# A change to a kernel

A Trainium2 kernel in Tile for eight cores. Each change is traced through the code before it is run; then its result is given, and at the end why.

## The inputs

From the reference program:

~~~python
kernel_name = 'mk_prb_d1_jaxref_r4_2d5e0e'
~~~

The reference program's inputs, by name, type and shape, before any split over the cores:

~~~text
L0_attn_x: bfloat16 [2, 2048, 512]
L0_attn_Wq: bfloat16 [16, 32, 32]
L0_attn_Wdkv: bfloat16 [16, 128, 32]
L0_attn_Wuk: bfloat16 [16, 128, 32]
L0_attn_Wuv: bfloat16 [16, 128, 32]
L0_attn_ln_g: bfloat16 [16, 128]
L0_attn_ln_b: bfloat16 [16, 128]
L0_attn_Wo_h: bfloat16 [16, 32, 32]
L0_attn_Wo: bfloat16 [512, 512]
L0_attn_bo: bfloat16 [512]
L0_ffn_gate_w: bfloat16 [512, 8]
L0_ffn_gate_b: bfloat16 [8]
L0_ffn_expert_w: bfloat16 [8, 512, 512]
L0_ffn_expert_b: bfloat16 [8, 512]
~~~

## The kernel

This version passes the check below. Lines that stand in the diff are not repeated here, as marked.

~~~python
import math
import concourse.bass as bass
from concourse import mybir
F32 = mybir.dt.float32
BF = mybir.dt.bfloat16
AF = mybir.ActivationFunctionType
ALU = mybir.AluOpType
AX = mybir.AxisListType
ET = mybir.EngineType
RG = [list(range(8))]
EPS = 1e-5
def input_shard_spec():
    hd = ("core_a", "core_b")
    return {
        "L0_attn_x": ("hbm", None, None),
        "L0_attn_Wq": (hd, None, None),
        "L0_attn_Wdkv": (hd, None, None),
        "L0_attn_Wuk": (hd, None, None),
        "L0_attn_Wuv": (hd, None, None),
        "L0_attn_ln_g": (hd, None),
        "L0_attn_ln_b": (hd, None),
        "L0_attn_Wo_h": (hd, None, None),
    }
def kernel(tc, ins, outs):
    from contextlib import ExitStack
    with ExitStack() as ctx:
        _body(ctx, tc, ins, outs)
def _body(ctx, tc, ins, outs):
    nc = tc.nc
    x = ins["L0_attn_x"]
    out = outs[0]
    const = ctx.enter_context(tc.sbuf_pool(name="const", bufs=1))
    work = ctx.enter_context(tc.sbuf_pool(name="work", bufs=3))
    pp = ctx.enter_context(tc.sbuf_pool(name="pp", bufs=8))
# ... lines 35 to 40 stand in the diff
        (eng or nc.sync).dma_start(
            out=xb[c][:, n0:n1, :],
            in_=x[0, 512 * c + 128 * n0 : 512 * c + 128 * n1, :].rearrange("(n p) d -> p n d", p=128),
        )
    def wload(name, pat, shape, eng=None):
        t = const.tile(shape, BF, name=name)
        (eng or nc.sync).dma_start(out=t[:], in_=pat)
        return t
    load_xb(0, nc.sync, 0, 2)
    load_xb(0, nc.scalar, 2, 4)
    wd = wload("wd", ins["L0_attn_Wdkv"][:, :, :].rearrange("h l d -> l h d"), [128, 4, 32])
    g4 = wload("g4", ins["L0_attn_ln_g"][:, :], [4, 128])
    wuk = wload("wuk", ins["L0_attn_Wuk"][:, :, :].rearrange("h l d -> l h d"), [128, 4, 32])
    wq = wload("wq", ins["L0_attn_Wq"][:, :, :].rearrange("h i j -> (h i) j"), [128, 32])
    wuv = wload("wuv", ins["L0_attn_Wuv"][:, :, :].rearrange("h l d -> l h d"), [128, 4, 32], nc.scalar)
    woh = wload("woh", ins["L0_attn_Wo_h"][:, :, :].rearrange("h i j -> (h i) j"), [128, 32], nc.scalar)
    b4 = wload("b4", ins["L0_attn_ln_b"][:, :], [4, 128], nc.scalar)
    load_xb(1)
    gw = wload("gw", ins["L0_ffn_gate_w"][:, :].rearrange("(k p) e -> p k e", p=128), [128, 4, 8])
    gb = wload("gb", ins["L0_ffn_gate_b"][:].partition_broadcast(128), [128, 8])
    we = [None] * 8
    be = [None] * 8
    ew = ins["L0_ffn_expert_w"]
    def load_we(e):
        we[e] = wload(f"we{e}", ew[e, :, :].rearrange("(k p) o -> p k o", p=128), [128, 4, 512])
        be[e] = wload(f"be{e}", ins["L0_ffn_expert_b"][e, :].partition_broadcast(128), [128, 512])
    load_we(0)
    bo = wload("bo", ins["L0_attn_bo"][:].partition_broadcast(128), [128, 512])
    load_we(1)
    load_we(2)
    load_xb(2)
    load_we(3)
    wo = wload("wo", ins["L0_attn_Wo"][:, :].rearrange("(n p) f -> p n f", p=128), [128, 4, 512])
    load_we(4)
    load_we(5)
# ... lines 76 to 84 stand in the diff
        out=ident[:], in_=ident[:], compare_op=ALU.not_equal, fill=1.0, base=0,
        pattern=[[-1, 128]], channel_multiplier=1,
# ... lines 87 to 94 stand in the diff
    nc.vector.memset(bm4[:], 0.0)
    for h in range(4):
        nc.vector.memset(bm[32 * h : 32 * h + 32, 32 * h : 32 * h + 32], 1.0)
# ... lines 98 to 108 stand in the diff
    xn = const.tile([128, 16, 128], BF, name="xn")
    kk = const.tile([128, 16, 4, 32], BF, name="kk")
    pr = const.tile([128, 2048], BF, name="pr")
    snd = [const.tile([128, 8, 128], BF, name=f"snd{e}") for e in range(4)]
# ... lines 113 to 122 stand in the diff
        nc.vector.bn_aggr(mv[:, n, :], st[:])
    def st_rsq(n0, n1):
        nc.scalar.activation(rl[:, n0:n1], mv[:, n0:n1, 1], AF.Ln, bias=epst[:])
        nc.scalar.activation(rr[:, n0:n1], rl[:, n0:n1], AF.Exp, scale=-0.5)
    def st_xn(n0, n1):
        for n in range(n0, n1):
            nc.vector.tensor_scalar(
                xn[:, n, :], xb[n // 4][:, n % 4, bass.ds(gsel * 128, 128)], mv[:, n, 0:1], rr[:, n : n + 1],
                ALU.subtract, ALU.mult,
            )
    def st_B(n0, n1, bank, cp=None):
# ... lines 134 to 150 stand in the diff
        for n in range(n0, n1):
            nc.tensor.matmul(
# ... lines 153 to 171 stand in the diff
        for n in range(n0, n1):
            nc.tensor.transpose(
# ... lines 174 to 180 stand in the diff
            nc.tensor.matmul(
# ... lines 182 to 252 stand in the diff
            q0 = 256 * u + (128 if (j == u and i == 1) else 0)
            n = 256 * (u + 1) - q0
            for h in range(4):
                hs = slice(32 * h, 32 * h + 32)
                nc.tensor.matmul(
                    (sa, sb)[h // 2][:, h % 2, 256 * i : 256 * i + n],
                    kT[hs, 128 * kt : 128 * kt + 128], qT[hs, q0 : q0 + n],
                    start=True, stop=True, tile_position=(32 * h, 0),
                )
    def exps(u, j, sa, sb):
        W = 512 if j < u else 384
        P = []
        for s_ in (sa, sb):
            t = pp.tile([128, 2, 512], BF, name="P", tag="P")
            nc.scalar.activation(t[:, :, 0:W], s_[:, :, 0:W], AF.Exp)
            if j == u:
                v = t[:].rearrange("p h (i c) -> p h i c", i=2)[:, :, :, 0:128]
                nc.gpsimd.affine_select(
                    out=v, in_=v, pattern=[[0, 2], [0, 2], [1, 128]], compare_op=ALU.is_ge, fill=0.0,
                    base=0, channel_multiplier=-1,
                )
            P.append(t)
        return P
    groups = [(u, j) for u in range(8) for j in [u] + list(range(u))]
    G = len(groups)
# ... lines 278 to 375 stand in the diff
    woT = const.tile([128, 4, 512], BF, name="woT")
    def prep_wo(k, bank):
# ... lines 378 to 402 stand in the diff
            for h in range(4):
                for qb in range(2):
                    if j == u and i == 1:
                        if qb == 0:
                            continue
                        c0 = 256
                    else:
                        c0 = 256 * i + 128 * qb
                    nc.tensor.matmul(
                        acc[:, qb, h, :], P_[h // 2][:, h % 2, c0 : c0 + 128], V[:, kt, h, :],
                        start=(first and i == 0 and h == 0 and qb == 0), stop=(j == u - 1 or u == 0),
                        skip_group_check=True,
                    )
# ... lines 416 to 422 stand in the diff
            o[:], av[:, :, 0:32], rd[:].unsqueeze(2).broadcast_to([128, 8, 32]), ALU.mult
        )
        fo[u] = o
    def finish_T(u, bank):
        t = bank.bitcast(BF)
        of = fo[u][:].rearrange("p (b h) e -> p b (h e)", b=2)
# ... lines 429 to 435 stand in the diff
    def exchange(e):
        with tc.collective(replica_groups=RG, shared_outs=[rcv[e][:]], sems=1) as cc:
            (sem,) = cc.sems
            inc = cc.remote_dma_broadcast_einops(
                rcv[e][:], snd[e][:].rearrange("p s q -> p (s q)"), remote_sem=sem,
                rearrange="R p (S q) -> S p R q",
            )
            cc.wait_inc(sem, inc, acquire=[rcv[e][:]])
    def outproj(e, bank):
        rv = rcv[e][:].rearrange("p (g b) q -> p g b q", b=2)
        for g in range(4):
            nc.tensor.matmul(
# ... lines 448 to 454 stand in the diff
            inc = cc.remote_dma_broadcast_einops(
                evr[e][:], res[e][:], remote_sem=sem, repeat="R p f -> S p R f"
            )
            cc.wait_inc(sem, inc, acquire=[evr[e][:]])
        for b in range(2):
            nc.sync.dma_start(
# ... lines 461 to 507 stand in the diff
    for u in range(7):
# ... lines 509 to 559 stand in the diff
~~~

## The check

Each version is built for the chip and then run in the instruction-level simulator with its race detector on. The run must end, and the outputs must be finite and agree with the reference within bounds. A version can fail by a data race, a semaphore race, a deadlock, NaN or inf, wrong values, a read of memory that it has not written, or a refusal by the build. The simulator fills memory that was never written with NaN and refuses most reads of bytes that still belong to an earlier tile. Tile gives a tile its slot at its first write; tiles of one tag take their slots in the order in which the code first writes them, while other ready work may be reordered; a deadlock over slots is found when the kernel is built. The race detector takes semaphore waits and drains, with what follows from them, as order. Queue order serves between TensorE's matmuls and transposes, except in the row-tile case below; on another engine it does not order a compute instruction's write after an earlier compute instruction's read, whatever the distance. It also counts as data races, when nothing orders them, two engines on one PSUM bank and 32-partition quadrant, reads included; two matmuls from different row tiles of one tiling mode into one bank and quadrant; and two Pool instructions in which different Q7 cores both read or both write the same 16 partitions, the cores being counted from each operand's start partition. A wait on an engine's compute instruction covers its earlier compute instructions. Most reads of SBUF or PSUM bytes last written under another tensor's name are refused, padding included.

## Change 1, to the kernel above

~~~diff
--- before.py
+++ after.py
@@ -35,6 +35,9 @@
     ps_sc = ctx.enter_context(tc.psum_pool(name="ps_sc", bufs=3))
     ps_acc = ctx.enter_context(tc.psum_pool(name="ps_acc", bufs=1))
     ps_f = ctx.enter_context(tc.psum_pool(name="ps_f", bufs=1))
+    pid = nc.partition_id()
+    bsel = pid % 2
+    gsel = pid // 2
     nc.scalar.preload_act_table_set("natural_log_exp_and_others")
     xb = [const.tile([128, 4, 512], BF, name=f"xb{c}") for c in range(4)]
     def load_xb(c, eng=None, n0=0, n1=4):
@@ -76,9 +79,7 @@
     load_we(6)
     load_we(7)
     load_xb(3)
-    pid = nc.partition_id()
-    bsel = pid % 2
-    gsel = pid // 2
+    ctx.enter_context(tc.manual_schedule(engines={ET.PE, ET.Activation, ET.DVE, ET.Pool}))
     ident = const.tile([128, 128], BF, name="ident")
     nc.gpsimd.memset(ident[:], 0.0)
     nc.gpsimd.affine_select(
@@ -87,8 +88,6 @@
     )
     epst = const.tile([128, 1], F32, name="epst")
     nc.vector.memset(epst[:], EPS)
-    cen = const.tile([128, 128], BF, name="cen")
-    nc.vector.tensor_scalar(cen[:], ident[:], 1.0, -1.0 / 128, ALU.mult, ALU.add)
     bm = const.tile([128, 128], BF, name="bm")
     nc.vector.memset(bm[:], 0.0)
     bm4 = const.tile([128, 4], BF, name="bm4")
@@ -98,11 +97,12 @@
         nc.vector.memset(bm4[32 * h : 32 * h + 32, h : h + 1], 1.0)
     ones = const.tile([128, 128], BF, name="ones")
     nc.vector.memset(ones[:], 1.0)
+    cen = const.tile([128, 128], BF, name="cen")
+    nc.vector.tensor_scalar(cen[:], ident[:], 1.0, -1.0 / 128, ALU.mult, ALU.add)
     xnT = const.tile([128, 2048], BF, name="xnT")
     kT = const.tile([128, 2048], BF, name="kT")
     qT = const.tile([128, 2048], BF, name="qT")
     V = const.tile([128, 16, 4, 33], BF, name="V")
-    nc.gpsimd.memset(V[:, :, :, 32:33], 1.0)
     mv = const.tile([128, 16, 2], F32, name="mv")
     rr = const.tile([128, 16], F32, name="rr")
     rl = const.tile([128, 16], F32, name="rl")
@@ -113,10 +113,14 @@
     rcv = [const.tile([128, 8, 128], BF, name=f"rcv{e}") for e in range(4)]
     res = [const.tile([128, 512], BF, name=f"res{e}") for e in range(4)]
     evr = [const.tile([128, 8, 512], BF, name=f"evr{e}") for e in range(4)]
-    for e in range(4):
-        nc.gpsimd.memset(snd[e][:], 0.0)
     def scratch():
         return ps_sc.tile([128, 2, 512], F32, name="sc", tag="sc")
+    def sF():
+        return ps_f.tile([128, 512], F32, name="ft", tag="ft")[:]
+    def sA():
+        return ps_acc.tile([128, 512], F32, name="acc", tag="acc")[:]
+    def sS():
+        return scratch()[:, 0, :]
     def st_stats(n):
         st = work.tile([128, 6], F32, name="st")
         nc.vector.bn_stats(st[:], xb[n // 4][:, n % 4, :])
@@ -134,17 +138,17 @@
         t = bank.bitcast(BF)
         for n in range(n0, n1):
             nc.tensor.transpose(t[:, 128 * (n - n0) : 128 * (n - n0) + 128], xn[:, n, :], ident[:])
-        (cp or nc.vector.tensor_copy)(xnT[:, 128 * n0 : 128 * n1], t[:, 0 : 128 * (n1 - n0)])
+        return lambda: (cp or nc.vector.tensor_copy)(xnT[:, 128 * n0 : 128 * n1], t[:, 0 : 128 * (n1 - n0)])
     def st_C1(n0, n1, bank):
         cs = slice(128 * n0, 128 * n1)
         t = bank[:, 0 : 128 * (n1 - n0)]
         nc.tensor.matmul(t, Gb[:], xnT[:, cs], start=True, stop=True)
-        nc.vector.tensor_tensor(pr[:, cs], t, xnT[:, cs], ALU.mult)
+        return lambda: nc.vector.tensor_tensor(pr[:, cs], t, xnT[:, cs], ALU.mult)
     def st_C2(n0, n1, bank, cp=None):
         cs = slice(128 * n0, 128 * n1)
         t = bank[:, 0 : 128 * (n1 - n0)]
         nc.tensor.matmul(t, Qb[:], xnT[:, cs], start=True, stop=True)
-        (cp or nc.vector.tensor_copy)(qT[:, cs], t)
+        return lambda: (cp or nc.vector.tensor_copy)(qT[:, cs], t)
     vcs = {}
     def st_D(n0, n1, bank):
         m = 4 * (n1 - n0)
@@ -153,19 +157,25 @@
                 bank[:, 4 * (n - n0) : 4 * (n - n0) + 4], pr[:, 128 * n : 128 * n + 128], bm4[:],
                 start=True, stop=True,
             )
-        vc = work.tile([128, 16], F32, name="vc")
-        nc.vector.tensor_scalar(vc[:, 0:m], bank[:, 0:m], 0.0, EPS, ALU.max, ALU.add)
-        vcs[n0] = vc
-    def st_rk(n0, n1, eng=None):
+        def post():
+            vc = work.tile([128, 16], F32, name="vc")
+            nc.vector.tensor_scalar(vc[:, 0:m], bank[:, 0:m], 0.0, EPS, ALU.max, ALU.add)
+            vcs[n0] = vc
+        return post
+    rks = {}
+    def st_rk(n0, n1):
         m = 4 * (n1 - n0)
         vl = work.tile([128, 16], F32, name="vl")
         rk = work.tile([128, 16], F32, name="rk")
         nc.scalar.activation(vl[:, 0:m], vcs[n0][:, 0:m], AF.Ln)
         nc.scalar.activation(rk[:, 0:m], vl[:, 0:m], AF.Exp, scale=-0.5)
-        (eng or nc.gpsimd).tensor_tensor(
+        rks[n0] = rk
+    def st_kk(n0, n1, eng):
+        m = 4 * (n1 - n0)
+        eng.tensor_tensor(
             kk[:, n0:n1, :, :].rearrange("p n h d -> p (n h) d"),
             xn[:, n0:n1, :].rearrange("p n (h d) -> p (n h) d", h=4),
-            rk[:, 0:m].unsqueeze(2).broadcast_to([128, m, 32]), ALU.mult,
+            rks[n0][:, 0:m].unsqueeze(2).broadcast_to([128, m, 32]), ALU.mult,
         )
     def st_E(n0, n1, bank, cp=None):
         t = bank.bitcast(BF)
@@ -174,7 +184,7 @@
                 t[:, 128 * (n - n0) : 128 * (n - n0) + 128],
                 kk[:, n, :, :].rearrange("p h d -> p (h d)"), ident[:],
             )
-        (cp or nc.vector.tensor_copy)(kT[:, 128 * n0 : 128 * n1], t[:, 0 : 128 * (n1 - n0)])
+        return lambda: (cp or nc.vector.tensor_copy)(kT[:, 128 * n0 : 128 * n1], t[:, 0 : 128 * (n1 - n0)])
     def st_F(n0, n1, bank):
         m = n1 - n0
         for n in range(n0, n1):
@@ -182,71 +192,12 @@
                 bank[:, 128 * (n - n0) : 128 * (n - n0) + 128], kT[:, 128 * n : 128 * n + 128], Nb[:],
                 start=True, stop=True,
             )
-        nc.vector.tensor_tensor(
+        return lambda: nc.vector.tensor_tensor(
             V[:, n0:n1, :, 0:32],
             bank[:, 0 : 128 * m].rearrange("p (n h e) -> p n h e", n=m, h=4),
             cv[:].rearrange("p (h e) -> p h e", h=4).unsqueeze(1).broadcast_to([128, m, 4, 32]),
             ALU.add,
         )
-    for n in (0, 1):
-        st_stats(n)
-    st_rsq(0, 2)
-    st_xn(0, 2)
-    p = scratch()
-    nc.tensor.matmul(p[:, 0, 0:128], cen[:], wd[:].rearrange("p h d -> p (h d)"), start=True, stop=True)
-    wc = const.tile([128, 128], BF, name="wc")
-    nc.scalar.copy(wc[:], p[:, 0, 0:128])
-    p2 = scratch()
-    nc.tensor.matmul(p2[:, 0, 0:4], g4[:], ident[0:4, 0:4], start=True, stop=True)
-    nc.tensor.matmul(p2[:, 0, 4:8], b4[:], ident[0:4, 0:4], start=True, stop=True)
-    gbT = const.tile([128, 8], BF, name="gbT")
-    nc.scalar.copy(gbT[:], p2[:, 0, 0:8])
-    def masked(lhsT, rhs, name, scale=1.0):
-        q = scratch()
-        nc.tensor.matmul(q[:, 0, 0:128], lhsT, rhs, start=True, stop=True)
-        t = const.tile([128, 128], BF, name=name)
-        nc.vector.scalar_tensor_tensor(t[:], q[:, 0, 0:128], scale, bm[:], ALU.mult, ALU.mult)
-        return t
-    Gb = masked(wc[:], wc[:], "Gb", 1.0 / 128)
-    wcg = const.tile([128, 4, 32], BF, name="wcg")
-    nc.vector.tensor_tensor(
-        wcg[:], wc[:].rearrange("p (h d) -> p h d", h=4),
-        gbT[:, 0:4].unsqueeze(2).broadcast_to([128, 4, 32]), ALU.mult,
-    )
-    wcgf = wcg[:].rearrange("p h d -> p (h d)")
-    def blk(src, name):
-        t = const.tile([128, 4, 32], BF, name=name)
-        nc.gpsimd.tensor_tensor(
-            t[:], src[:].unsqueeze(1).broadcast_to([128, 4, 32]),
-            bm[:].rearrange("p (h d) -> p h d", h=4), ALU.mult,
-        )
-        return t[:].rearrange("p h d -> p (h d)")
-    wq_b = blk(wq, "wq_b")
-    woh_b = blk(woh, "woh_b")
-    def transp(src, name):
-        q = scratch()
-        qb = q[:, 0, :].bitcast(BF)
-        nc.tensor.transpose(qb[:, 0:128], src, ident[:])
-        t = const.tile([128, 128], BF, name=name)
-        nc.scalar.copy(t[:], qb[:, 0:128])
-        return t
-    s = scratch()
-    st_B(0, 2, s[:, 0, :])
-    wqT = transp(wq_b, "wqT")
-    T1 = masked(wuk[:].rearrange("p h d -> p (h d)"), wcgf, "T1")
-    s = scratch()
-    st_C1(0, 2, s[:, 0, :])
-    q = scratch()
-    nc.tensor.matmul(q[:, 0, 0:128], wqT[:], T1[:], start=True, stop=True)
-    Qb = const.tile([128, 128], BF, name="Qb")
-    nc.scalar.mul(Qb[:], q[:, 0, 0:128], 1.0 / math.sqrt(128.0))
-    s = scratch()
-    st_D(0, 2, s[:, 0, :])
-    st_rk(0, 2, nc.vector)
-    s = scratch()
-    st_C2(0, 2, s[:, 0, :], nc.scalar.copy)
-    s = scratch()
-    st_E(0, 2, s[:, 0, :])
     def scores(u, j, sa, sb):
         for i in range(2):
             kt = 2 * j + i
@@ -278,98 +229,64 @@
     SA = {}
     SB = {}
     P = {}
-    SA[0] = scratch()
-    SB[0] = scratch()
-    scores(*groups[0], SA[0], SB[0])
-    P[0] = exps(*groups[0], SA[0], SB[0])
-    for n in (2, 3):
-        st_stats(n)
-    st_rsq(2, 4)
-    st_xn(2, 4)
-    s = scratch()
-    st_B(2, 4, s[:, 0, :])
-    s = scratch()
-    st_C1(2, 4, s[:, 0, :])
-    st_C2(2, 4, s[:, 1, :])
-    s = scratch()
-    st_D(2, 4, s[:, 0, :])
-    st_rk(2, 4, nc.vector)
-    s = scratch()
-    st_E(2, 4, s[:, 0, :])
-    T2 = masked(wuv[:].rearrange("p h d -> p (h d)"), wcgf, "T2")
-    wohT = transp(woh_b, "wohT")
-    q = scratch()
-    nc.tensor.matmul(q[:, 0, 0:128], T2[:], wohT[:], start=True, stop=True)
-    Nb = const.tile([128, 128], BF, name="Nb")
-    nc.vector.tensor_copy(Nb[:], q[:, 0, 0:128])
-    q = scratch()
-    nc.tensor.matmul(q[:, 0, 0:4], wuv[:].rearrange("p h d -> p (h d)"), gbT[:, 4:8], start=True, stop=True)
-    bws = const.tile([128, 4], F32, name="bws")
-    nc.vector.tensor_tensor(bws[:], q[:, 0, 0:4], bm4[:], ALU.mult)
-    bw1 = const.tile([128, 1], F32, name="bw1")
-    nc.vector.reduce_sum(bw1[:], bws[:], axis=AX.X)
-    bwb = const.tile([128, 128], BF, name="bwb")
-    nc.vector.tensor_scalar(bwb[:], ones[:], bw1[:], None, ALU.mult)
-    q = scratch()
-    nc.tensor.matmul(q[:, 0, 0:128], bwb[:], wohT[:], start=True, stop=True)
-    cv = const.tile([128, 128], F32, name="cv")
-    nc.vector.tensor_copy(cv[:], q[:, 0, 0:128])
-    s = scratch()
-    st_F(0, 4, s[:, 0, :])
     own = {}
     S8 = const.tile([128, 8], F32, name="S8")
     def gate_sum(bank):
         for k in range(4):
             nc.tensor.matmul(bank[:, 0:8], ones[:], gw[:, k, :], start=(k == 0), stop=(k == 3))
-        nc.vector.tensor_copy(S8[:], bank[:, 0:8])
-    def own_dve(c):
+        return lambda: nc.vector.tensor_copy(S8[:], bank[:, 0:8])
+    def own_x(c):
+        xo = const.tile([128, 512], BF, name=f"xo{c}")
+        nc.vector.tensor_copy(xo[:], xb[c][:, bass.ds(gsel, 1), :].rearrange("p n d -> p (n d)"))
+        acc = const.tile([128, 512], F32, name=f"facc{c}")
+        nc.gpsimd.tensor_tensor(acc[:], xo[:], bo[:], ALU.add)
+        own[c] = dict(xo=xo, acc=acc)
+    def own_n(c):
         mo = const.tile([128, 2], F32, name=f"mo{c}")
         nc.vector.tensor_copy(mo[:, 0:1], mv[:, 4 * c : 4 * c + 4, 0][:, bass.ds(gsel, 1)])
         nc.vector.tensor_copy(mo[:, 1:2], rr[:, 4 * c : 4 * c + 4][:, bass.ds(gsel, 1)])
-        xo = const.tile([128, 512], BF, name=f"xo{c}")
-        nc.vector.tensor_copy(xo[:], xb[c][:, bass.ds(gsel, 1), :].rearrange("p n d -> p (n d)"))
         xno = const.tile([128, 512], BF, name=f"xno{c}")
-        nc.vector.tensor_scalar(xno[:], xo[:], mo[:, 0:1], mo[:, 1:2], ALU.subtract, ALU.mult)
-        acc = const.tile([128, 512], F32, name=f"facc{c}")
-        nc.gpsimd.tensor_tensor(acc[:], xo[:], bo[:], ALU.add)
-        own[c] = dict(mo=mo, xo=xo, xno=xno, acc=acc)
-    def own_T(c, key, bank):
+        nc.vector.tensor_scalar(xno[:], own[c]["xo"][:], mo[:, 0:1], mo[:, 1:2], ALU.subtract, ALU.mult)
+        own[c].update(mo=mo, xno=xno)
+    def own_T(c, key, bank, cp=None):
         t = bank.bitcast(BF)
         for k in range(4):
             nc.tensor.transpose(t[:, 128 * k : 128 * k + 128], own[c][key][:, 128 * k : 128 * k + 128], ident[:])
         d = const.tile([128, 512], BF, name=f"{key}T{c}")
-        nc.vector.tensor_copy(d[:], t[:, 0:512])
         own[c][key + "T"] = d
+        return lambda: (cp or nc.vector.tensor_copy)(d[:], t[:, 0:512])
     def own_gate(c, bank):
         rT, mo = own[c]["xoT"], own[c]["mo"]
         for k in range(4):
             nc.tensor.matmul(
                 bank[:, 0:8], rT[:, 128 * k : 128 * k + 128], gw[:, k, :], start=(k == 0), stop=(k == 3)
             )
-        lg = work.tile([128, 8], F32, name="lg")
-        nc.vector.scalar_tensor_tensor(lg[:], S8[:], mo[:, 0:1], bank[:, 0:8], ALU.mult, ALU.subtract)
-        nr = work.tile([128, 1], F32, name="nr")
-        nc.vector.tensor_scalar(nr[:], mo[:, 1:2], -1.0, None, ALU.mult)
-        lg2 = work.tile([128, 8], F32, name="lg2")
-        nc.vector.scalar_tensor_tensor(lg2[:], lg[:], nr[:], gb[:], ALU.mult, ALU.add)
-        m8 = work.tile([128, 8], F32, name="m8")
-        nc.vector.max(m8[:], lg2[:])
-        w = const.tile([128, 8], F32, name=f"w{c}")
-        nc.vector.tensor_scalar(w[:], lg2[:], m8[:, 1:2], 0.5, ALU.is_ge, ALU.mult)
-        own[c]["w"] = w
+        def post():
+            lg = work.tile([128, 8], F32, name="lg")
+            nc.vector.scalar_tensor_tensor(lg[:], S8[:], mo[:, 0:1], bank[:, 0:8], ALU.mult, ALU.subtract)
+            nr = work.tile([128, 1], F32, name="nr")
+            nc.vector.tensor_scalar(nr[:], mo[:, 1:2], -1.0, None, ALU.mult)
+            lg2 = work.tile([128, 8], F32, name="lg2")
+            nc.vector.scalar_tensor_tensor(lg2[:], lg[:], nr[:], gb[:], ALU.mult, ALU.add)
+            m8 = work.tile([128, 8], F32, name="m8")
+            nc.vector.max(m8[:], lg2[:])
+            w = const.tile([128, 8], F32, name=f"w{c}")
+            nc.vector.tensor_scalar(w[:], lg2[:], m8[:, 1:2], 0.5, ALU.is_ge, ALU.mult)
+            own[c]["w"] = w
+        return post
     ft = {}
     def ffn_mm(c, e, ks):
         if 0 in ks:
-            ft[(c, e)] = ps_f.tile([128, 512], F32, name="ft", tag="ft")
+            ft[(c, e)] = sF()
         t = ft[(c, e)]
         xT = own[c]["xnoT"]
         for k in ks:
-            nc.tensor.matmul(t[:], xT[:, 128 * k : 128 * k + 128], we[e][:, k, :], start=(k == 0), stop=(k == 3))
+            nc.tensor.matmul(t, xT[:, 128 * k : 128 * k + 128], we[e][:, k, :], start=(k == 0), stop=(k == 3))
     def ffn_post(c, e):
-        t = ft[(c, e)]
+        t = ft.pop((c, e))
         acc = own[c]["acc"]
         z = work.tile([128, 512], BF, name="z")
-        nc.vector.tensor_tensor(z[:], t[:], be[e][:], ALU.add)
+        nc.vector.tensor_tensor(z[:], t, be[e][:], ALU.add)
         y = work.tile([128, 512], BF, name="y")
         nc.vector.tensor_scalar(y[:], z[:], 0.0, own[c]["w"][:, e : e + 1], ALU.max, ALU.mult)
         nc.gpsimd.tensor_tensor(acc[:], acc[:], y[:], ALU.add)
@@ -378,25 +295,7 @@
         t = bank.bitcast(BF)
         for n in range(4):
             nc.tensor.transpose(t[:, 128 * n : 128 * n + 128], wo[:, n, 128 * k : 128 * k + 128], ident[:])
-        nc.vector.tensor_copy(woT[:, k, :], t[:, 0:512])
-    for n in range(4, 8):
-        st_stats(n)
-    st_rsq(4, 8)
-    st_xn(4, 8)
-    s = scratch()
-    st_B(4, 8, s[:, 0, :])
-    s = scratch()
-    st_C1(4, 8, s[:, 0, :])
-    st_C2(4, 8, s[:, 1, :])
-    s = scratch()
-    st_D(4, 8, s[:, 0, :])
-    own_dve(0)
-    s = scratch()
-    own_T(0, "xno", s[:, 0, :])
-    own_T(0, "xo", s[:, 1, :])
-    s = scratch()
-    gate_sum(s[:, 0, :])
-    own_gate(0, s[:, 1, :])
+        return lambda: nc.vector.tensor_copy(woT[:, k, :], t[:, 0:512])
     def pv(u, j, P_, acc, first):
         for i in range(2):
             kt = 2 * j + i
@@ -416,7 +315,7 @@
     fo = {}
     def finish_dve(u, acc):
         rd = work.tile([128, 8], F32, name="rd")
-        av = acc[:].rearrange("p b h e -> p (b h) e")
+        av = acc.rearrange("p b h e -> p (b h) e")
         nc.vector.reciprocal(rd[:], av[:, :, 32])
         o = work.tile([128, 8, 32], BF, name="o")
         nc.vector.tensor_tensor(
@@ -429,7 +328,7 @@
         for b in range(2):
             nc.tensor.transpose(t[:, 128 * b : 128 * b + 128], of[:, b, :], ident[:])
         h = 2 * (u % 2)
-        nc.vector.tensor_copy(
+        return lambda: nc.vector.tensor_copy(
             snd[u // 2][:].rearrange("p (g b) q -> p g b q", b=2)[:, h : h + 2, bass.ds(bsel, 1), :],
             t[:, 0:256].rearrange("p (g b q) -> p g b q", g=2, b=1),
         )
@@ -448,7 +347,7 @@
                 bank, rv[:, g, bass.ds(bsel, 1), :].rearrange("p b q -> p (b q)"), woT[:, g, :],
                 start=(g == 0), stop=(g == 3),
             )
-        nc.vector.tensor_tensor(res[e][:], bank, own[e]["acc"][:], ALU.add)
+        return lambda: nc.vector.tensor_tensor(res[e][:], bank, own[e]["acc"][:], ALU.add)
     def gather(e):
         with tc.collective(replica_groups=RG, shared_outs=[evr[e][:]], sems=1) as cc:
             (sem,) = cc.sems
@@ -461,47 +360,167 @@
                 out=out[b, 512 * e : 512 * e + 512, :].rearrange("(g q) d -> q g d", q=128),
                 in_=evr[e][:].rearrange("p (g b) d -> p g b d", b=2)[:, :, b, :],
             )
+    nc.gpsimd.memset(V[:, :, :, 32:33], 1.0)
+    for n in (0, 1):
+        st_stats(n)
+    st_rsq(0, 2)
+    st_stats(2)
+    p = sF()
+    nc.tensor.matmul(p[:, 0:128], cen[:], wd[:].rearrange("p h d -> p (h d)"), start=True, stop=True)
+    wc = const.tile([128, 128], BF, name="wc")
+    nc.scalar.copy(wc[:], p[:, 0:128])
+    p2 = sA()
+    nc.tensor.matmul(p2[:, 0:4], g4[:], ident[0:4, 0:4], start=True, stop=True)
+    gbT = const.tile([128, 8], BF, name="gbT")
+    nc.scalar.copy(gbT[:, 0:4], p2[:, 0:4])
+    st_xn(0, 2)
+    def masked(bank, lhsT, rhs, name, scale=1.0):
+        nc.tensor.matmul(bank[:, 0:128], lhsT, rhs, start=True, stop=True)
+        t = const.tile([128, 128], BF, name=name)
+        nc.vector.scalar_tensor_tensor(t[:], bank[:, 0:128], scale, bm[:], ALU.mult, ALU.mult)
+        return t
+    def blk(src, name):
+        t = const.tile([128, 4, 32], BF, name=name)
+        nc.gpsimd.tensor_tensor(
+            t[:], src[:].unsqueeze(1).broadcast_to([128, 4, 32]),
+            bm[:].rearrange("p (h d) -> p h d", h=4), ALU.mult,
+        )
+        return t[:].rearrange("p h d -> p (h d)")
+    def transp(bank, src, name):
+        qb = bank.bitcast(BF)
+        nc.tensor.transpose(qb[:, 0:128], src, ident[:])
+        t = const.tile([128, 128], BF, name=name)
+        nc.scalar.copy(t[:], qb[:, 0:128])
+        return t
+    wq_b = blk(wq, "wq_b")
+    woh_b = blk(woh, "woh_b")
+    for e in range(4):
+        nc.gpsimd.memset(snd[e][:], 0.0)
+    b = st_B(0, 2, sS(), nc.scalar.copy)
+    Gb = masked(sS(), wc[:], wc[:], "Gb", 1.0 / 128)
+    wcg = const.tile([128, 4, 32], BF, name="wcg")
+    nc.vector.tensor_tensor(
+        wcg[:], wc[:].rearrange("p (h d) -> p h d", h=4),
+        gbT[:, 0:4].unsqueeze(2).broadcast_to([128, 4, 32]), ALU.mult,
+    )
+    wcgf = wcg[:].rearrange("p h d -> p (h d)")
+    b()
+    wqT = transp(sS(), wq_b, "wqT")
+    b = st_C1(0, 2, sF())
+    T1 = masked(sA(), wuk[:].rearrange("p h d -> p (h d)"), wcgf, "T1")
+    b()
+    q = sS()
+    nc.tensor.matmul(q[:, 0:128], wqT[:], T1[:], start=True, stop=True)
+    Qb = const.tile([128, 128], BF, name="Qb")
+    nc.scalar.mul(Qb[:], q[:, 0:128], 1.0 / math.sqrt(128.0))
+    b = st_D(0, 2, sS())
+    b()
+    st_rk(0, 2)
+    b = st_C2(0, 2, sS(), nc.scalar.copy)
+    b()
+    st_stats(3)
+    st_kk(0, 2, nc.vector)
+    st_rsq(2, 4)
+    b = st_E(0, 2, sF())
+    b()
+    st_xn(2, 4)
+    SA[0] = scratch()
+    SB[0] = scratch()
+    scores(*groups[0], SA[0], SB[0])
+    P[0] = exps(*groups[0], SA[0], SB[0])
+    b = st_B(2, 4, sA())
+    b()
+    T2 = masked(sF(), wuv[:].rearrange("p h d -> p (h d)"), wcgf, "T2")
+    b = st_C1(2, 4, sS())
+    b()
+    b = st_C2(2, 4, sA())
+    b()
+    b = st_D(2, 4, sF())
+    b()
+    st_rk(2, 4)
+    st_stats(4)
+    st_kk(2, 4, nc.vector)
+    wohT = transp(sS(), woh_b, "wohT")
+    b = st_E(2, 4, sA())
+    b()
+    q = sF()
+    nc.tensor.matmul(q[:, 0:128], T2[:], wohT[:], start=True, stop=True)
+    nc.tensor.matmul(q[:, 128:132], b4[:], ident[0:4, 0:4], start=True, stop=True)
+    Nb = const.tile([128, 128], BF, name="Nb")
+    nc.vector.tensor_copy(Nb[:], q[:, 0:128])
+    nc.vector.tensor_copy(gbT[:, 4:8], q[:, 128:132])
+    st_stats(5)
+    q = sA()
+    nc.tensor.matmul(q[:, 0:4], wuv[:].rearrange("p h d -> p (h d)"), gbT[:, 4:8], start=True, stop=True)
+    bws = const.tile([128, 4], F32, name="bws")
+    nc.vector.tensor_tensor(bws[:], q[:, 0:4], bm4[:], ALU.mult)
+    bw1 = const.tile([128, 1], F32, name="bw1")
+    nc.vector.reduce_sum(bw1[:], bws[:], axis=AX.X)
+    bwb = const.tile([128, 128], BF, name="bwb")
+    nc.vector.tensor_scalar(bwb[:], ones[:], bw1[:], None, ALU.mult)
+    q = sF()
+    nc.tensor.matmul(q[:, 0:128], bwb[:], wohT[:], start=True, stop=True)
+    cv = const.tile([128, 128], F32, name="cv")
+    nc.vector.tensor_copy(cv[:], q[:, 0:128])
+    st_stats(6)
+    st_stats(7)
+    st_rsq(4, 8)
+    own_x(0)
+    own_n(0)
+    b = st_F(0, 4, sA())
+    b()
+    st_xn(4, 8)
+    b = st_B(4, 8, sF())
+    b()
     ex = {g: [] for g in range(G + 2)}
+    pre = {g: [] for g in range(G + 2)}
     dv = {g: [] for g in range(G + 2)}
     ac = {g: [] for g in range(G + 2)}
-    pre = {g: [] for g in range(G + 2)}
     po = {g: [] for g in range(G + 2)}
-    ac[0] += [lambda: st_rk(4, 8, nc.vector)]
-    ex[1] += [lambda k: st_E(4, 8, k)]
-    ex[2] += [lambda k: st_F(4, 8, k)]
-    dv[2] += [lambda: own_dve(1)]
-    ex[3] += [lambda k: own_T(1, "xno", k), lambda k: own_T(1, "xo", k)]
-    ex[4] += [lambda k: own_gate(1, k)]
+    ex[-1] = [lambda k: st_C1(4, 8, k), lambda k: st_C2(4, 8, k)]
+    ex[0] += [lambda k: st_D(4, 8, k), gate_sum]
+    ac[0] += [lambda: st_rk(4, 8)]
+    pre[1] += [lambda: st_kk(4, 8, nc.vector)]
+    ex[1] += [lambda k: st_E(4, 8, k), lambda k: own_T(0, "xno", k)]
+    ex[2] += [lambda k: own_T(0, "xo", k)]
+    ex[3] += [lambda k: st_F(4, 8, k), lambda k: own_gate(0, k)]
     for i, n in enumerate(range(8, 12)):
         dv[i] += [lambda n=n: st_stats(n)]
-    ac[4] += [lambda: st_rsq(8, 12)]
-    pre[4] += [lambda: st_xn(8, 12)]
+    ac[3] += [lambda: st_rsq(8, 12)]
+    pre[5] += [lambda: st_xn(8, 12)]
     ex[5] += [lambda k: st_B(8, 12, k)]
-    ex[6] += [lambda k: st_C1(8, 12, k)]
-    ex[6] += [lambda k: st_C2(8, 12, k)]
+    ex[6] += [lambda k: st_C1(8, 12, k), lambda k: st_C2(8, 12, k)]
+    ex[7] += [lambda k: st_D(8, 12, k)]
+    ac[7] += [lambda: st_rk(8, 12)]
+    pre[8] += [lambda: st_kk(8, 12, nc.vector)]
     ex[8] += [lambda k: st_E(8, 12, k)]
-    ex[7] += [lambda k: st_D(8, 12, k)]
-    ac[8] += [lambda: st_rk(8, 12, nc.vector)]
     ex[9] += [lambda k: st_F(8, 12, k)]
+    dv[5] += [lambda: own_x(1)]
+    dv[6] += [lambda: own_n(1)]
+    ex[8] += [lambda k: own_T(1, "xno", k)]
+    ex[9] += [lambda k: own_T(1, "xo", k)]
+    ex[10] += [lambda k: own_gate(1, k)]
     for k_ in range(4):
-        ex[(8, 9, 10, 10)[k_]] += [lambda k, k_=k_: prep_wo(k_, k)]
+        ex[(10, 12, 12, 13)[k_]] += [lambda k, k_=k_: prep_wo(k_, k)]
     for i, n in enumerate(range(12, 16)):
-        dv[8 + i] += [lambda n=n: st_stats(n)]
+        dv[9 + i] += [lambda n=n: st_stats(n)]
     ac[12] += [lambda: st_rsq(12, 16)]
-    pre[12] += [lambda: st_xn(12, 16)]
-    ex[13] += [lambda k: st_B(12, 16, k)]
-    ex[14] += [lambda k: st_C1(12, 16, k), lambda k: st_C2(12, 16, k)]
-    ex[15] += [lambda k: st_D(12, 16, k)]
-    ac[16] += [lambda: st_rk(12, 16, nc.vector)]
-    ex[16] += [lambda k: st_E(12, 16, k)]
-    ex[17] += [lambda k: st_F(12, 16, k)]
-    dv[10] += [lambda: own_dve(2)]
-    ex[12] += [lambda k: own_T(2, "xno", k)]
-    ex[13] += [lambda k: own_T(2, "xo", k)]
-    ex[15] += [lambda k: own_gate(2, k)]
-    dv[18] += [lambda: own_dve(3)]
-    ex[19] += [lambda k: own_T(3, "xno", k), lambda k: own_T(3, "xo", k)]
-    ex[20] += [lambda k: own_gate(3, k)]
+    pre[14] += [lambda: st_xn(12, 16)]
+    ex[14] += [lambda k: st_B(12, 16, k)]
+    ex[15] += [lambda k: st_C1(12, 16, k), lambda k: st_C2(12, 16, k)]
+    ex[16] += [lambda k: st_D(12, 16, k)]
+    ac[16] += [lambda: st_rk(12, 16)]
+    pre[18] += [lambda: st_kk(12, 16, nc.gpsimd)]
+    ex[19] += [lambda k: st_E(12, 16, k)]
+    ex[20] += [lambda k: st_F(12, 16, k)]
+    dv[13] += [lambda: own_x(2)]
+    dv[14] += [lambda: own_n(2)]
+    ex[17] += [lambda k: own_T(2, "xno", k), lambda k: own_T(2, "xo", k)]
+    ex[18] += [lambda k: own_gate(2, k)]
+    dv[20] += [lambda: own_x(3)]
+    dv[21] += [lambda: own_n(3)]
+    ex[23] += [lambda k: own_T(3, "xno", k), lambda k: own_T(3, "xo", k)]
+    ex[24] += [lambda k: own_gate(3, k)]
     ends = {}
     for g, (u, j) in enumerate(groups):
         ends[u] = g
@@ -509,51 +528,52 @@
         ex[ends[u] + 2] = [lambda k, u=u: finish_T(u, k)] + ex[ends[u] + 2]
         if u % 2 == 1:
             po[ends[u] + 2] += [lambda u=u: exchange(u // 2)]
-    for e, s_ in ((0, 11), (1, 18), (2, 26)):
+    for e, s_ in ((0, 13), (1, 21), (2, 30)):
         ex[s_] += [lambda k, e=e: outproj(e, k)]
         po[s_] += [lambda e=e: gather(e)]
+    F0 = 3
     blocks = [(c, e) for c in range(4) for e in range(8)]
     acc = {}
     def do_pv(g):
         u, j = groups[g]
         first = j == u
         if first:
-            acc[u] = ps_acc.tile([128, 2, 4, 33], F32, name="acc", tag="acc")
+            acc[u] = sA()[:, 0:264].rearrange("p (b h e) -> p b h e", b=2, h=4)
         pv(u, j, P.pop(g), acc[u], first)
         if g == ends[u]:
             finish_dve(u, acc[u])
-    with tc.manual_schedule(engines={ET.PE, ET.Activation, ET.DVE, ET.Pool}):
-        SA[1] = scratch()
-        for g in range(G):
-            if g + 1 < G:
-                SB[g + 1] = scratch()
-                scores(*groups[g + 1], SA[g + 1], SB[g + 1])
-                P[g + 1] = exps(*groups[g + 1], SA[g + 1], SB[g + 1])
-            for f in ac[g] + pre[g]:
-                f()
-            if g >= 1:
-                do_pv(g - 1)
-            blkc = blocks[g] if g < len(blocks) else None
-            if blkc:
-                ffn_mm(*blkc, (0, 1))
-            if g + 2 < G:
-                SA[g + 2] = scratch()
-            assert len(ex[g]) <= 2, (g, len(ex[g]))
-            if ex[g]:
-                x_ = SA[g + 2] if g + 2 < G else scratch()
-                for i, f in enumerate(ex[g]):
-                    f(x_[:, i, :])
-            if blkc:
-                ffn_mm(*blkc, (2, 3))
-                ffn_post(*blkc)
-            for f in dv[g]:
-                f()
-            for f in po[g]:
-                f()
-        do_pv(G - 1)
-        x_ = scratch()
-        finish_T(7, x_[:, 0, :])
-        exchange(3)
-        x_ = scratch()
-        outproj(3, x_[:, 0, :])
-        gather(3)
+    def extras(g, x_):
+        assert len(ex[g]) <= 2, (g, len(ex[g]))
+        posts = [f(x_[:, i, :]) for i, f in enumerate(ex[g])]
+        for f in posts:
+            f()
+    SA[1] = scratch()
+    extras(-1, SA[1])
+    for g in range(G):
+        if g + 1 < G:
+            SB[g + 1] = scratch()
+            scores(*groups[g + 1], SA[g + 1], SB[g + 1])
+            P[g + 1] = exps(*groups[g + 1], SA[g + 1], SB[g + 1])
+        for f in pre[g]:
+            f()
+        if g >= 1:
+            do_pv(g - 1)
+        blkc = blocks[g - F0] if 0 <= g - F0 < len(blocks) else None
+        if blkc:
+            ffn_mm(*blkc, (0, 1))
+        if g + 2 < G:
+            SA[g + 2] = scratch()
+        if ex[g]:
+            extras(g, SA[g + 2] if g + 2 < G else scratch())
+        if blkc:
+            ffn_mm(*blkc, (2, 3))
+            ffn_post(*blkc)
+        for f in dv[g] + ac[g] + po[g]:
+            f()
+    do_pv(G - 1)
+    x_ = scratch()
+    finish_T(7, x_[:, 0, :])()
+    exchange(3)
+    x_ = scratch()
+    outproj(3, x_[:, 0, :])()
+    gather(3)
~~~

### Trace

1. The diff, hunk by hunk.
- `pid`, `bsel`, `gsel` move above the loads. `manual_schedule` for PE, Activation, DVE and Pool now opens before the constants, so those four queues follow code order.
- `cen` moves after `ones`. The `V` ones column and the `snd` memsets move to after the helper definitions.
- `sF`, `sA`, `sS` return APs on `ps_f` (1 bank), `ps_acc` (1 bank) and one half of an `sc` tile (2 banks, 3 slots).
- `st_B`, `st_C1`, `st_C2`, `st_D`, `st_E`, `st_F`, `gate_sum`, `own_T`, `own_gate`, `prep_wo`, `finish_T` and `outproj` now issue their PE work and return the evacuation as a closure.
- `st_rk` is split into `st_rk` and `st_kk`; `own_dve` into `own_x` and `own_n`.
- The prologue is rewritten on these. `gbT` is filled in two parts.
- The `ex`, `pre`, `dv`, `ac`, `po` tables get new steps, with `F0 = 3`. `extras` issues all functions of a step, then all posts.

2. Banks: 3 x 2 + 1 + 1 = 8, which is the whole of PSUM. `acc[u]` is columns 0:264 of a 512-column tile, and 2*4*33 = 264, so the rearrange holds. `finish_dve` now takes an AP and its `(b h)` merge has strides 132 and 33, which merge.

3. Does the prologue deadlock over slots in code order? `sS()` tiles: `st_B(0,2)`, `Gb`, `wqT` take three slots. The fourth, the `Qb` product, needs one of these slots, and the readers of `st_B` (`b()`) and of `Gb` stand before it. The next, `st_D`, needs another of these slots, already read. `SA[0]` and `SB[0]` need slots read by the `wqT` copy and the `Qb` mul or later, all earlier in the code. `sF()`: `p` is read by `scalar.copy` before `st_C1(0,2)`; each later one is read before the next. `sA()`: `p2`, `T1`, `st_B(2,4)`, `st_C2(2,4)`, `st_E(2,4)`, `bws`, `st_F(0,4)`, each read before the next. No cycle there.

4. Does any prologue read precede its write? `wcg` reads `gbT[:, 0:4]`, written from `p2`. The `bws` matmul reads `gbT[:, 4:8]`, copied from `q[:, 128:132]` just before. `st_C1` needs `Gb`, which `masked` writes at once. `st_F(0, 4)` needs `Nb`, `cv` and kT 0:512, all written by then. In the `q` bank the second `start=True` clears bits only; the Trainium skill's page on PSUM says data stays, so `q[:, 0:128]` survives.

5. Loop slots. At g=0: `SA[1]` was written by `extras(-1)`, `SB[1]` by scores(1,1), and `SA[2]` is the third, first written by `st_D`. At g=1, `SB[2]` needs the slot of `SA[1]` or `SB[1]`, both read by exps traced at g=0. A middle trip, g=13, repeats this. At g=34 and 35 there is no `SA[g+2]`, and `ex[34]`, `ex[35]` are empty. The slots close.

6. Timetable of groups: ends are 0, 2, 5, 9, 14, 20, 27, 35, so G=36. Scores of group 3 (u=2) run at g=2: kT 4..7 comes from `ex[1]`, qT from `ex[-1]`. Its pv runs at g=4, with V from `ex[3]`. Group 10 (u=4): scores at g=9, kT from `ex[8]`, qT from `ex[6]`; pv at 11, V from `ex[9]`. Group 21 (u=6): scores at g=20, kT from `ex[19]`; pv at 22, V from `ex[20]`. All are in time.

7. FFN: block (0,0) at g=3 needs `w`, set by the gate's post in `ex[3]`, and `ffn_post` stands after `extras`. Block (1,0) at g=11 has its gate in `ex[10]`; (2,0) at 19 in `ex[18]`; (3,0) at 27 in `ex[24]`. c=0 ends at g=10, before `outproj(0)` at 13.

8. The `assert len(ex[g]) <= 2`: `finish_T` is put in front at 2, 4, 7, 11, 16, 22, 29. That gives `ex[2]`=2, `ex[7]`=2, `ex[16]`=2. `ex[10]` is gate(1) and prep_wo(0); `ex[12]` is prep_wo(1), (2); `ex[13]` is prep_wo(3), outproj(0). The assert holds.

9. New question: posts are delayed to the end of a step, so does the second function of any step read what the first one's post writes? Pairs: (`C1`, `C2`) both read xnT from an earlier step; (`D`, `gate_sum`) and (`E`, `own_T`) are independent; (`F`, `own_gate`) at 3 reads `xoT` posted at 2; (`own_gate(1)`, `prep_wo(0)`) are independent. The pair at 13 remains.

10. `ex[(10, 12, 12, 13)[k_]]` puts `prep_wo(3)` in `ex[13]`. The later loop over `((0, 13), ...)` appends `outproj(0)`. `posts = [f(x_[:, i, :]) for i, f in enumerate(ex[g])]` first calls prep_wo(3): four transposes into bank 0, returning `lambda: nc.vector.tensor_copy(woT[:, k, :], t[:, 0:512])`, not yet run. It then calls outproj(0), whose loop `for g in range(4)` issues matmuls with `woT[:, g, :]`. At g=3 this reads `woT[:, 3, :]`, 512 bf16 in each of 128 partitions. Only afterwards does `for f in posts` run the copy.

11. Does something else write `woT[:, 3, :]` earlier, or turn the order round? `woT` is a `const` tile; its printed writers are the four prep_wo copies: k=0 at g=10, k=1 and 2 at g=12, k=3 in the posts of g=13. Dependencies come from traced accesses, so the later copy becomes a write after a read and waits for the matmul. With that dependency no reordering between PE and DVE helps. The read meets memory never written, on all cores and on every schedule. In the old code the copy ran inside `prep_wo`, which finished at step 10, before outproj(0) at 11.

12. Remaining places. `outproj(1)` at 21 and `outproj(2)` at 30 follow all copies; exchanges at 4, 11, 22 precede their readers. `st_kk` on `nc.gpsimd` at 18 touches only SBUF. `own_n(3)` at 21 reads `rr` of 12..15, set at g=12. The K=4 matmul behind the K=128 one in the `q` bank has both on TensorE and no second row tile of the same mode. No earlier certain fault shows.

13. Weighing: the read of `woT[:, 3, :]` is certain. NaN would follow in `res[0]`, but the uninitialised read itself comes first. The forecast is a read of never-written memory, with NaN as the nearest alternative label.

Verdict before the run: it reads memory that it has not written, or goes out of bounds (chance of passing: 4 in 100).

### Result

The version read memory that it had not written, or went out of bounds.

~~~text
concourse.bass_interp.WorkerFailure: Worker process crashed during simulation: 3 (exit code 1), 8 (exit code 1)
Worker 3 raised RuntimeError: Attempt to read data for sbuf tensor woT_235 (id: 70) accessed memory that's uninitialized
(The other workers' errors are in this exception's `raised`, and on stderr.)
~~~

## Trying a fix

Steps 10 and 11 found it: worker 3's uninitialized read of `woT_235` is `outproj(0)` reading `woT[:, 3, :]` before the copy of `prep_wo(3)`, queued in the same `ex[13]`. That copy must run in an earlier step; `ex[11]` holds only `finish_T(3)`. No other printed pair has this slip.

~~~diff
--- before.py
+++ after.py
@@ -502,5 +502,5 @@
     ex[10] += [lambda k: own_gate(1, k)]
     for k_ in range(4):
-        ex[(10, 12, 12, 13)[k_]] += [lambda k, k_=k_: prep_wo(k_, k)]
+        ex[(10, 12, 12, 11)[k_]] += [lambda k, k_=k_: prep_wo(k_, k)]
     for i, n in enumerate(range(12, 16)):
         dv[9 + i] += [lambda n=n: st_stats(n)]
~~~

All four `woT` copies now run by the end of step 12, before `outproj(0)` at 13. `ex[11]` grows to two functions, within the assert, and they use separate halves of one `sc` tile. No tile or byte is added. The remaining risk is a later fault that the early stop hid, in the collectives or the late groups; the recounted timetable shows none. Chance of passing: 87 in 100.

The patched version passed the check.

The pass confirms that the order of `prep_wo(3)` and `outproj(0)` was the only fault the check finds; the patched version was not run on a chip. The patch cures it: the copy is now traced before its reader, so the reader waits for it, and no tile is added. It gives up only the change's placing of `prep_wo(3)` at step 13. Moving `outproj(0)` and `gather(0)` to step 14, whose `ex` holds one function, is another place, untested.

## Why change 1 failed

The rule comes from the check and the message: most reads of SBUF bytes that nothing has written are refused, as this matmul's was. A traced dependency runs from an earlier access to a later one, so a write traced after its reader can only wait for that reader. Before the change, `prep_wo` issued its copy itself and stood in earlier steps than `outproj(0)`. A chip would be harmed too, by the code's own order: the matmul would use whatever bytes lie in that slice, and `res[0]` would be wrong (not run).

The trace in hindsight. Steps 10 and 11 decided it, after step 9 asked the right question about delayed posts. Step 3 is false in "`SA[0]` and `SB[0]` need slots read by the `wqT` copy and the `Qb` mul or later": the `wqT` slot goes to `st_C2(0, 2)`, while `SA[0]` takes the `Qb` slot and `SB[0]` the `st_D(0, 2)` slot. Both are read earlier, so the conclusion stands. Step 9 is false in "The pair at 13 remains": steps 2, 7, 9, 12, 16, 17 and 23 also hold pairs that it does not list. None of them reads what its partner's post writes. The patched version settles for the simulator the doubts about slots, banks and the timetable. No second fault showed.

To carry over. When evacuations are turned into closures run after all functions of a step, check every pair sharing a step for a second function that reads what the first one's closure writes, with table entries appended by later loops included.
